# A change to a kernel

A Trainium2 kernel in raw Bass. Each change is traced through the code before it is run; then its result is given, and at the end why.

## The inputs

From the reference program:

~~~python
kernel_name = 'mk_flamingo_gated_d2_seqx_r8_30edf2'
~~~

The reference program's inputs, by name, type and shape:

~~~text
x: float32 [8, 256, 256]
ctx_1024: float32 [8, 64, 128]
g_xattn: float32 [2]
g_ffn: float32 [2]
L0_xattn_Wq: float32 [256, 2048]
L0_xattn_Wk: float32 [128, 2048]
L0_xattn_Wv: float32 [128, 2048]
L0_xattn_Wo: float32 [2048, 256]
L0_xattn_gq: float32 [128]
L0_xattn_gk: float32 [128]
L0_ffn_router_weight: float32 [64, 256]
L0_ffn_e_bias: float32 [64]
L0_ffn_w_gate: float32 [64, 256, 88]
L0_ffn_w_up: float32 [64, 256, 88]
L0_ffn_w_down: float32 [64, 88, 256]
L0_ffn_sh_gate: float32 [256, 88]
L0_ffn_sh_up: float32 [256, 88]
L0_ffn_sh_down: float32 [88, 256]
L1_xattn_Wq: float32 [256, 256]
L1_xattn_bq: float32 [256]
L1_xattn_Wk: float32 [128, 256]
L1_xattn_bk: float32 [256]
L1_xattn_Wv: float32 [128, 256]
L1_xattn_bv: float32 [256]
L1_xattn_Wkv_dca: float32 [128, 512]
L1_xattn_bkv_dca: float32 [512]
L1_xattn_qn_w: float32 [16]
L1_xattn_qn_b: float32 [16]
L1_xattn_kn_w: float32 [16]
L1_xattn_kn_b: float32 [16]
L1_xattn_kn_dca_w: float32 [16]
L1_xattn_kn_dca_b: float32 [16]
L1_xattn_Wo: float32 [256, 256]
L1_xattn_bo: float32 [256]
L1_ffn_gate_weight: float32 [8, 256]
L1_ffn_gate_up_weights: float32 [8, 352, 256]
L1_ffn_down_weights: float32 [8, 256, 176]
L1_ffn_shared_gate_up: float32 [704, 256]
L1_ffn_shared_down: float32 [256, 352]
~~~

## The kernel

This version passes the check below. Parts that the changes do not touch are left out, as marked.

~~~python
from contextlib import ExitStack
import concourse.bass as bass
from concourse import mybir
F32 = mybir.dt.float32
F32R = mybir.dt.float32r
I32 = mybir.dt.int32
ACT = mybir.ActivationFunctionType
ALU = mybir.AluOpType
AX = mybir.AxisListType
P = 128
B, SQ, DIM = 8, 256, 256
SKV, CDIM = 64, 128
# ... lines 13 to 15 left out
NG = NT // G
C = DIM // P
H0, D0 = 16, 128
# ... lines 19 to 25 left out
FC = -(-W1 // P)
# ... lines 27 to 29 left out
class Ring:
    def __init__(self, banks, full, free):
        self.banks, self.full, self.free = banks, full, free
    def end(self):
        return RingEnd(self)
class RingEnd:
    def __init__(self, ring):
        self.ring, self.base, self.even, self.k = ring, 0, 0, 0
    def at(self, before, each=0, i=0):
# ... lines 39 to 41 left out
        pos, bank = self.base + self.k, self.ring.banks[(self.even + self.k) % len(self.ring.banks)]
        self.k += 1
        return pos, bank
    def fill(self, pe):
        pos, bank = self._take()
        if not (isinstance(pos, int) and pos < len(self.ring.banks)):
            pe.wait_ge(self.ring.free, pos - len(self.ring.banks) + 1)
        return bank
    def read(self, eng):
        pos, bank = self._take()
        eng.wait_ge(self.ring.full, pos + 1)
        return bank
    def evacuated(self, eng, back=1):
        eng.wait_ge(self.ring.free, self.base + self.k - back + 1)
# ... lines 56 to 59 left out
        self.eng, self.sem, self.base, self.k = eng, sem, 0, 0
# ... lines 61 to 66 left out
    def wait(self, k=None):
        self.eng.wait_ge(self.sem, self.base + (self.k if k is None else k))
def flamingo(nc, a, out, stages=4):
    with ExitStack() as ctx:
        def sb(name, shape, dt=F32, scope=ctx):
            return scope.enter_context(nc.sbuf_tensor(name, shape, dt))
        def sem(name):
            return ctx.enter_context(nc.semaphore(name))
        bank = [ctx.enter_context(nc.psum_tensor(f"bank{n}", [P, 512], F32)) for n in range(8)]
        q_ring = Ring([bank[0], bank[1]], sem("q_full"), sem("q_free"))
        s_ring = Ring([bank[2], bank[3]], sem("s_full"), sem("s_free"))
# ... lines 78 to 89 left out
        same = ExitStack()
        xnT = sb("xnT", [P, C, G * P], scope=same)
        same.close()
# ... lines 93 to 104 left out
        before = sb("before", [P, 8, 8])
# ... lines 106 to 115 left out
        part = [soft[:, n // 4, (n % 4) * 256:(n % 4 + 1) * 256] for n in range(16)]
        ctx_rows = sb("ctx_rows", [P, CDIM])
        gqk = sb("gqk", [P, 2])
        gscale = sb("gscale", [P, 1])
        first = ExitStack()
        loaded = ExitStack()
        wq = sb("wq", [P, C, H0 * D0], scope=loaded)
        loaded.close()
# ... lines 124 to 139 stand in the diff
        prob = soft[:, 0, :]
        ksb = soft[:, 1:3, :].rearrange("p j (h d) -> p (j h) d", d=D0)
        ksq = attnT[:].rearrange("p b h t -> p (b h) t")
        kstat = sb("kstat", [P, 2, H0], scope=first)
        kT = sb("kT", [P, H0, P], scope=first)
        vw = sb("vw", [P, 2, 8, DIM], scope=first)
        qvar = sb("qvar", [P, G * H0], scope=first)
        rq = sb("rq", [P, G * H0], scope=first)
        first.close()
        rows = ExitStack()
        xw = sb("xw", [P, 2, G, ROW], scope=rows)
        y2_rows = sb("y2_rows", [P, 2, K0 * DIM], scope=rows)
        y2_sum = sb("y2_sum", [P, 2, DIM], scope=rows)
        keyT = sb("keyT", [P, T // 2], scope=rows)
        rows.close()
        gu_hi = sb("gu_hi", [P, 2 * G * ROW + 2 * K0 * DIM + 2 * DIM + T // 2], F32R)[:, 0:C * 5 * 4 * F1].rearrange(
            "p (c e g n) -> p c e g n", c=C, e=5, g=2)
        second = ExitStack()
        sh_g = sb("sh_g", [I0, G * P], scope=second)
        sh_h = sb("sh_h", [I0, G * P], scope=second)
        w_gu = sb("w_gu", [P, 4, 2, C, 2 * I0], scope=second)
        w_dn = sb("w_dn", [I0, 4, 2, DIM], scope=second)
        xg = sb("xg", [P, 4, 2, ROW], scope=second)
        xgT = sb("xgT", [P, 2, 2, C, P], scope=second)
        act_g = sb("act_g", [I0, 2, 2 * P], scope=second)
        act_h = sb("act_h", [I0, 2, 2 * P], scope=second)
        y = sb("y", [P, 4, 2, DIM], scope=second)
        src_now = sb("src_now", [P, 4, 2], I32, scope=second)
        dst_now = sb("dst_now", [P, 4, 2], I32, scope=second)
        second.close()
        loaded = ExitStack()
        gu1 = sb("gu1", [P, C, 5, 2, 2 * F1], scope=loaded)
        loaded.close()
# ... lines 173 to 183 left out
        heads = ExitStack()
        qk1_sq = sb("qk1_sq", [P, QK, D1], scope=heads)
        q1T = sb("q1T", [P, C, G * P], scope=heads)
        heads.close()
# ... lines 188 to 192 left out
        k_blocks = sb("k_blocks", [P, 2, C, 8, SKV])
# ... lines 194 to 196 left out
        ctx1T = sb("ctx1T", [P, 2, 3 * SKV])
# ... lines 198 to 202 left out
        bo1 = sb("bo1", [1, DIM])
        qn = sb("qn", [P, 2, D1])
        kn = sb("kn", [P, 2, D1])
        table = nc.dram_tensor("table", (T + 1, ROW), F32, kind="Internal").ap()
        y2 = nc.dram_tensor("y2", (K0 * T + E0 * CAP, DIM), F32, kind="Internal").ap()
        const_ready = sem("const_ready")
        ident_zero = sem("ident_zero")
        x_loaded = sem("x_loaded")
# ... lines 211 to 217 stand in the diff
        dve_chain = sem("dve_chain")
        wait_done, pe_wait_done, pool_wait_done = sem("wait_done"), sem("pe_wait_done"), sem("pool_wait_done")
        xn_ready = sem("xn_ready")
        kn_ready = sem("kn_ready")
        q2_ready = sem("q2_ready")
        q2_split = sem("q2_split")
        wq_rounded = sem("wq_rounded")
        wq_split = sem("wq_split")
# ... lines 226 to 268 left out
        c1_full = sem("c1_full")
        c1_ready = sem("c1_ready")
        w_rounded = sem("w_rounded")
        w_split = sem("w_split")
        xn_rounded = sem("xn_rounded")
        xn_split = sem("xn_split")
        gate_shifted = sem("gate_shifted")
        gate_exp = sem("gate_exp")
# ... lines 277 to 284 stand in the diff
        QR, SR, TR, TRF = 2, 2, 4, 3
        Q3, S3, T3 = Q2 + QR * NG, S2 + SR * NG, T2 + TR * NG + 1
        NQ = E0 // 8
        Q4, S4, T4 = Q3 + 4 * NQ, S3 + 4 * NQ, T3 + 4 * NQ
        QA, SA, TA = 4, 8, 18
        W3 = 8 + 2 * 6
        TF = 6
        Q5, S5, T5 = Q4 + QA * NG, S4 + SA * NG, T4 + TA * NG
        QM, SM, TM, TMF = 20, 20, 20, 4
        block = ctx.enter_context(nc.Block())
        @block.sync
        def _(sp):
# ... lines 297 to 305 stand in the diff
                           T_PREP + T_STEP * (m - 2) - T_HEADS + 2)
                sp.dma_start(ctx_rows[:], ctx_d[m * P:(m + 1) * P, :]).then_inc(ctx_loaded, 16)
            sp.wait_ge(zero_ready, 1)
            for n in range(NT):
                sp.dma_start(y2[n * P * K0:(n + 1) * P * K0, :].rearrange("(p k) d -> p k d", p=P),
                             zeros[:, 0:DIM].unsqueeze(1).to_broadcast([P, K0, DIM])).then_inc(zeroed, 16)
            sp.dma_start(table[T:T + 1, :], zeros[0:1, 0:ROW]).then_inc(table_stored, 16)
            table_d = table[0:T, :].rearrange("(n p) r -> p n r", p=P)
            with sp.Fori(0, NG) as i:
# ... lines 315 to 321 left out
            for e in done1.values():
# ... lines 323 to 333 left out
            for b0 in (0, SKV):
                sp.dma_start(bkv1[b0:b0 + MAIN, :], a["L1_bkv_main"].partition_broadcast(MAIN)).then_inc(w3_loaded, 16)
                sp.dma_start(bkv1[b0 + MAIN:b0 + SKV, :], a["L1_xattn_bkv_dca"].partition_broadcast(
                    SKV - MAIN)).then_inc(w3_loaded, 16)
                for n, name in enumerate(("w", "b")):
                    sp.dma_start(kn[b0:b0 + MAIN, n, :], a["L1_xattn_kn_" + name].partition_broadcast(MAIN)).then_inc(
                        w3_loaded, 16)
                    sp.dma_start(kn[b0 + MAIN:b0 + SKV, n, :], a["L1_xattn_kn_dca_" + name].partition_broadcast(
                        SKV - MAIN)).then_inc(w3_loaded, 16)
# ... lines 343 to 345 left out
            with sp.Fori(1, NQ) as i:
# ... lines 347 to 361 left out
            def next_context(i):
                sp.wait_ge(t_ring.full, T4 + 1 if i is first_group else T4 + TF + TA * (i - 1) + 1)
# ... lines 364 to 369 left out
            full = (FC - 1) * P
            sp.dma_start(dn1[:, 0:FC - 1, :], a["L1_down"][0:full, :].rearrange("(f p) n -> p f n", p=P)).then_inc(
                w4_loaded, 16)
            sp.dma_start(dn1[0:W1 - full, FC - 1, :], a["L1_down"][full:W1, :]).then_inc(w4_loaded, 16)
            sp.dma_start(gate1[:], a["L1_gateT"].rearrange("(c p) e -> p c e", p=P)).then_inc(w4_loaded, 16)
            with sp.Fori(1, NG - 1) as i:
# ... lines 376 to 382 left out
        def _(pool):
# ... lines 384 to 392 left out
            pool.affine_select(out=before[:], in_=before[:], compare_op=ALU.is_gt, fill=0.0,
                               base=0, pattern=[[1, 8], [-1, 8]], channel_multiplier=0).then_inc(r_const, 1)
            pool.affine_select(out=ident[:], in_=ident[:], compare_op=ALU.not_equal, fill=1.0,
# ... lines 396 to 401 left out
            with pool.Fori(0, NG) as i:
# ... lines 403 to 426 left out
            with pool.Fori(0, NQ - 1) as i:
                experts(i, False)
            experts(NQ - 1, True)
            def combine(i):
                for j in range(G):
                    r, base = y2_rows[:, j % 2], 4 * (G * (i - 2) + j)
                    pool.wait_ge(y2_loaded[j % 2], 16 * (2 * i + j // 2 + 1))
                    for n, half in enumerate((4 * DIM, 2 * DIM, DIM)):
                        pool.tensor_tensor(r[:, 0:half], r[:, 0:half], r[:, half:2 * half],
# ... lines 436 to 451 left out
            def key_blocks(i):
                pool.wait_ge(t_ring.free, T4 + TA * i + (TF - 2 if i is first_group else 0))
                for b in range(2):
                    for c in range(C):
                        pool.tensor_tensor(
                            k_blocks[:, b, c], k1T[:, c, b * SKV:(b + 1) * SKV].unsqueeze(1).to_broadcast([P, 8, SKV]),
                            head_mask[:].unsqueeze(2).to_broadcast([P, 8, SKV]), ALU.mult).then_inc(k_blocks_ready, 1)
# ... lines 459 to 462 left out
            pool.affine_select(out=head_mask[:], in_=head_mask[:], compare_op=ALU.is_ge, fill=0.0, base=0,
                               pattern=[[-D1, 8]], channel_multiplier=1).then_inc(mask_step, 1)
            pool.wait_ge(mask_step, 2)
            pool.affine_select(out=head_mask[:], in_=head_mask[:], compare_op=ALU.is_ge, fill=0.0, base=D1 - 1,
# ... lines 467 to 472 left out
            with pool.Fori(1, NG - 1) as i:
# ... lines 474 to 479 left out
        def _(dve):
            qr = q_ring.end()
# ... lines 482 to 522 left out
                    dve.tensor_scalar(xn[:, j, :], x[:, G * i + j, :], mv[:, j, 0:1], rstd[:, j:j + 1],
                                      ALU.subtract, ALU.mult).then_inc(xn_ready, 1)
            def normed(i, eps):
                row_stats(i)
                row_roots(eps)
                row_apply(i)
            NORMED_CHAIN = 2 * G + 1 + ROOT_CHAIN
            def keys_in():
# ... lines 531 to 540 stand in the diff
                ch.wait()
                ch.add(dve.tensor_reduce(kstat[:, 0, :], ksq[:], AX.X, ALU.add))
                ch.wait()
                ch.add(dve.tensor_scalar(kstat[:, 0, :], kstat[:, 0, :], 1.0 / D0, EPS0, ALU.mult, ALU.add))
                ch.wait()
                inverse_root(kstat[:, 1, :], kstat[:, 0, :], H0)
                dve.tensor_tensor(ksb[:], ksb[:], over_head(kstat[:, 1, :], D0), ALU.mult).then_inc(kn_ready, 1)
            def over(v):
                return v.unsqueeze(2).to_broadcast([P, H0, SKV])
# ... lines 550 to 559 left out
            def softmax_pieces(i, par):
                def tile(j):
                    return raw[:, par, j, :].rearrange("p (h k) -> p h k", h=H0)
# ... lines 563 to 578 left out
                def divide(j, before):
                    if before is not None:
                        dve.wait_ge(t_ring.full, before)
# ... lines 582 to 586 left out
            keys_in()
            dve.wait_ge(gqk_loaded, 32)
            dve.scalar_tensor_tensor(out=gscale[:], in0=gqk[:, 0:1], scalar=float(D0) ** -0.5,
                                     in1=gqk[:, 1:2], op0=ALU.mult, op1=ALU.mult).then_inc(gqk_ready, 1)
            key_norm(1)
# ... lines 592 to 596 left out
            for g in range(4):
                dve.wait_ge(wq_rounded, g + 1)
                w = slice(512 * g, 512 * (g + 1))
                dve.tensor_tensor(wq_lo[:, :, w], wq[:, :, w], wq_hi[:, :, w], ALU.subtract).then_inc(wq_split, 1)
            def step(i, first_, last):
                qr.at(Q_PREP, Q_STEP, i)
                ch.at(PREP_CHAIN + STEP_CHAIN * i - (0 if first_ else SOFT_CHAIN))
                by_norm, maximum, shift, sums, divide = softmax_pieces(i - 1, (i + 1) % 2)
                t0 = T_PREP + T_STEP * i - T_HEADS + (0 if last else 2)
# ... lines 606 to 611 left out
                if not first_:
                    dve.wait_ge(s_ring.free, S_PREP + S_STEP * (i - 1) + 8)
                for h in range(H0):
                    dve.tensor_copy(qT[:, h % 3, :], qr.read(dve)[:]).then_inc(q_ring.free, 1)
# ... lines 616 to 621 left out
                                piece(j)
                    if h == 12 and not last:
                        row_stats(i + 1)
                    if h == 15 and not last:
                        row_roots(EPS0)
                dve.wait_ge(q_norm, 2 * i + 1)
                dve.tensor_copy(n_rows[:], n_bank[0:H0, :]).then_inc(n_copied, 1)
                if not last:
# ... lines 630 to 641 stand in the diff
                assert first_ or last or ch.k == STEP_CHAIN, (ch.k, STEP_CHAIN)
            dve.wait_ge(gates_ready, 1)
            dve.wait_ge(x_rest_loaded, 16)
            step(0, True, False)
            with dve.Fori(1, NG - 1) as i:
                step(i, False, False)
            step(NG - 1, False, True)
            normed(0, EPS0)
            def shared_product(i):
                qr.at(Q2, QR, i)
                for half in range(2):
                    dve.wait_ge(s_ring.free, S2 + SR * i + half + 1)
                    h = slice(half * 2 * P, (half + 1) * 2 * P)
                    dve.tensor_tensor(sh_h[:, h], sh_g[:, h], qr.read(dve)[0:I0, 0:2 * P],
                                      ALU.mult).then_inc(q_ring.free, 1)
            dve.wait_ge(s_ring.free, S_PREP + S_STEP * (NG - 1) + 8)
            by_norm, maximum, shift, sums, divide = softmax_pieces(NG - 1, (NG - 1) % 2)
            T_LAST = T2 - T_HEADS + TRF
# ... lines 660 to 702 left out
            for e in done1.values():
# ... lines 704 to 706 left out
            def route(i, last):
                ch.at(ROUTE_BASE + ROUTE_CHAIN * i)
                dve.wait_ge(t_ring.free, T2 + TRF + TR * i)
# ... lines 710 to 758 left out
                for half in range(2):
                    dve.tensor_tensor(keys2[:, :, half, :], tiles(t1), tiles(sel), ALU.mult).then_inc(key_ready, 1)
# ... lines 761 to 777 left out
            with dve.Fori(0, NG - 1) as i:
# ... lines 779 to 781 left out
            dve.wait_ge(t_ring.free, T2 + TR * NG)
# ... lines 783 to 808 left out
            def experts(i, last):
                qr.at(Q3, 4, i)
                for q in range(4):
                    if not (last and q):
                        stage_source(i + (q + 3) // 4, (q + 3) % 4)
                    dve.wait_ge(s_ring.free, S3 + 4 * i + q + 1)
                    b = qr.read(dve)
                    dve.tensor_tensor(act_h[:, q % 2, :], act_g[:, q % 2, :], b[0:I0, 0:2 * P],
                                      ALU.mult).then_inc(q_ring.free, 1)
# ... lines 818 to 827 left out
            with dve.Fori(1, NQ - 1) as i:
                experts(i, False)
            experts(NQ - 1, True)
            def project_keys(par):
                b = qr.read(dve)[:].rearrange("p (s h d) -> p s h d", s=2, h=H1)
                bias = bkv1[:].rearrange("p (s h d) -> p s h d", s=2, h=H1)
                def values(o, bt, v_):
                    rows = slice(o * SKV, (o + 1) * SKV)
                    return dve.tensor_tensor(
                        v_blocks[rows, par, bt, :, o, :], v_[rows].rearrange("p (q o) d -> p q o d", o=2)[:, :, o, :],
                        bias[rows, 1].rearrange("p (q o) d -> p q o d", o=2)[:, :, o, :], ALU.add)
                for o in range(2):
                    values(o, o, b[:, 1])
                dve.tensor_tensor(qk1[:, G * H1:QK, :], b[:, 0], bias[:, 0], ALU.add).then_inc(q_ring.free, 1)
                b = qr.read(dve)[:, 0:DIM].rearrange("p (h d) -> p h d", h=H1)
                values(0, 1, b)
                values(1, 0, b).then_inc(q_ring.free, 1)
            def project_queries():
                for half in range(2):
                    dve.tensor_tensor(
                        qk1[:, 2 * half * H1:2 * (half + 1) * H1, :].rearrange("p (j h) d -> p j (h d)", j=2),
                        qr.read(dve)[:].rearrange("p (j n) -> p j n", j=2),
                        bq1[:].unsqueeze(1).to_broadcast([P, 2, DIM]), ALU.add).then_inc(q_ring.free, 1)
            def centre(i):
                qr.evacuated(dve)
# ... lines 853 to 876 left out
            SPANS = ((0, MAIN), (MAIN, SKV))
# ... lines 878 to 880 left out
            def soft2_front(i, j):
                dve.wait_ge(s_ring.free, S4 + SA * i + 2 * j + 2)
# ... lines 883 to 910 left out
            def attention(i, norm, last):
                ch.at(ATT_BASE + FRONT_CHAIN + NORMED_CHAIN + ATT_CHAIN * i)
                qr.at(Q4 + QA, QA, i)
# ... lines 914 to 967 left out
            qr.at(Q4)
# ... lines 969 to 994 left out
            with dve.Fori(0, NG - 2) as i:
# ... lines 996 to 1018 left out
            def products(i, j):
                for p in range(5):
                    dve.wait_ge(s_ring.free, S5 + SM * i + 5 * j + p + 1)
                    b = qr.read(dve)
# ... lines 1023 to 1028 left out
                    ins.then_inc(q_ring.free, 1)
            def mixture(i, last):
                ch.at(MIX_BASE + MIX_CHAIN * i)
                qr.at(Q5, QM, i)
# ... lines 1033 to 1057 left out
            with dve.Fori(0, NG - 1) as i:
# ... lines 1059 to 1062 left out
        def _(act):
            sr, tr, qr = s_ring.end(), t_ring.end(), q_ring.end()
            act.dma_start(gates[:, 0:2], a["g_xattn"].partition_broadcast(P)).then_inc(gates_loaded, 16)
            act.dma_start(gates[:, 2:4], a["g_ffn"].partition_broadcast(P)).then_inc(gates_loaded, 16)
# ... lines 1067 to 1072 left out
            def context_in(par):
                act.activation(ctxK[:], tr.read(act)[:, 0:P], ACT.Copy).then_inc(t_ring.free, 1)
                b = tr.read(act)
                act.activation(ctxV[:, par, 0:P], b[:, 0:P], ACT.Copy)
                act.activation(ctxV[:, par, P:P + SKV], b[:, 0:SKV], ACT.Copy).then_inc(t_ring.free, 1)
            def keys_in():
                for g in range(4):
                    act.activation(kT[:, 4 * g:4 * g + 4, :], tr.read(act)[:].rearrange(
                        "p (h k) -> p h k", h=4), ACT.Copy, scale=gscale[:]).then_inc(t_ring.free, 1)
            def values_in():
                for p in range(8):
                    b = sr.read(act)
                    lo = vw[0:SKV, :, p, :]
                    act.activation(lo, b[0:SKV, :].rearrange("p (b n) -> p b n", b=2), ACT.Copy)
                    act.activation(vw[SKV:P, 0, p, :], b[SKV:P, DIM:2 * DIM], ACT.Copy)
                    act.activation(vw[SKV:P, 1, p, :], b[SKV:P, 0:DIM], ACT.Copy).then_inc(s_ring.free, 1)
            def exponential(i, j, par):
                act.wait_ge(shifted, G * i + j + 1)
                v = raw[:, par, j, :]
                act.activation(v, v, ACT.Exp).then_inc(exp_done, 1)
            def attn_out(j):
                for g in range(2):
                    act.activation(attnT[:, j % 2, 4 * g:4 * g + 4, :], tr.read(act)[:].rearrange(
                        "p (h t) -> p h t", h=4), ACT.Copy).then_inc(t_ring.free, 1)
            def tokens_in():
                for c in range(C):
                    b = tr.read(act)
# ... lines 1100 to 1115 stand in the diff
                tr.at(T_PREP - (0 if first_ else T_HEADS), T_STEP, i)
                if not last:
                    context_in((i + 1) % 2)
                def scores_out(pair):
                    b = sr.read(act)
                    act.activation(raw[:, i % 2, :, 2 * pair * SKV:2 * (pair + 1) * SKV],
                                   b[:].rearrange("p (j n) -> p j n", j=G), ACT.Copy).then_inc(s_ring.free, 1)
                exps, outs = {2: 0, 3: 1, 8: 2, 12: 3}, {5: 0, 8: 1, 12: 2, 15: 3}
                for h in range(H0):
                    qr.skip(1)
                    qr.evacuated(act)
# ... lines 1127 to 1137 left out
                values_in()
                if not last:
                    tokens_in()
                    keys_in()
            step(0, True, False)
            with act.Fori(1, NG - 1) as i:
                step(i, False, False)
            step(NG - 1, False, True)
            def route_front(i):
                sr.at(S2, SR, i)
                for c in range(C):
                    act.activation(xnT[:, c, :], tr.read(act)[:], ACT.Copy).then_inc(t_ring.free, 1)
                act.wait_ge(table_stored, 16 * i if i is not first_group else 16)
                act.activation(xw[:, i % 2, :, 0:DIM], xn[:], ACT.Copy)
                act.activation(sigs[:, i % 2, :], tr.read(act)[:, 0:G * E0], ACT.Sigmoid).then_inc(t_ring.free, 1)
                if i is not first_group:
                    act.wait_ge(q_ring.free, Q2 + QR * i)
                for half in range(2):
                    act.activation(sh_g[:, half * 2 * P:(half + 1) * 2 * P], sr.read(act)[0:I0, 0:2 * P],
                                   ACT.Silu).then_inc(s_ring.free, 1)
            first_group = 0
            exponential(NG - 1, 0, (NG - 1) % 2)
            tr.at(T2 - T_HEADS)
# ... lines 1161 to 1166 left out
            for e in done1.values():
                act.wait_ge(e, 1)
            def route(i, half, last):
                tr.at(T2 + TRF, TR, i)
                if not last:
                    route_front(i + 1)
                rows = slice(half * E0, (half + 1) * E0)
                act.activation(keyT[rows, bass.ds(G * P * (i - half * (NG // 2)), G * P)], tr.read(act)[rows, :],
                               ACT.Copy).then_inc(t_ring.free, 1)
            with act.Fori(0, NG // 2) as i:
                route(i, 0, False)
            with act.Fori(NG // 2, NG - 1) as i:
                route(i, 1, False)
            route(NG - 1, 1, True)
            tr.at(T2 + TR * NG)
            act.activation(slotsT[:], tr.read(act)[:, 0:E0], ACT.Copy).then_inc(t_ring.free, 1)
            def transposed(q):
                act.activation(xgT[:, q % 2], tr.read(act)[:].rearrange(
                    "p (e c t) -> p e c t", e=2, c=C), ACT.Copy).then_inc(t_ring.free, 1)
            def experts(i, last):
                tr.at(T3 + 1, 4, i)
                sr.at(S3, 4, i)
                for q in range(4):
                    act.activation(act_g[:, q % 2, :], sr.read(act)[0:I0, 0:2 * P],
                                   ACT.Silu).then_inc(s_ring.free, 1)
# ... lines 1192 to 1195 left out
            with act.Fori(0, NQ - 1) as i:
                experts(i, False)
            experts(NQ - 1, True)
            def front(i):
                b = tr.read(act)
                for kind, (lo, hi) in enumerate(((0, MAIN), (MAIN, SKV))):
                    dst = ctx1T[:, kind, :].rearrange("p (b k) -> p b k", b=3)
                    src = b[:, 0:P].rearrange("p (b k) -> p b k", b=2)
                    act.activation(dst[:, 0:2, lo:hi], src[:, :, lo:hi], ACT.Copy)
                    ins = act.activation(dst[:, 2, lo:hi], src[:, 0, lo:hi], ACT.Copy)
                ins.then_inc(t_ring.free, 1)
                for c in range(C):
                    act.activation(xnT[:, c, :], tr.read(act)[:], ACT.Copy).then_inc(t_ring.free, 1)
# ... lines 1209 to 1211 left out
            def keys1_in():
                act.activation(k1T[:], tr.read(act)[:, 0:C * P].rearrange("p (c t) -> p c t", c=C),
                               ACT.Copy).then_inc(t_ring.free, 1)
            def queries1_in():
                for c in range(C):
                    act.activation(q1T[:, c, :], tr.read(act)[:], ACT.Copy).then_inc(t_ring.free, 1)
            def scores_in(i):
                for j in range(G):
                    for c in range(C):
                        act.activation(soft[:, j, c * 512:(c + 1) * 512], sr.read(act)[:], ACT.Copy,
                                       scale=float(D1) ** -0.5).then_inc(s_ring.free, 1)
            def mixture_front():
                for c in range(C):
                    b = tr.read(act)
                    act.activation(xnT_hi[:, c, :], b[:], ACT.Copy)
                    act.activation(xnT[:, c, :], b[:], ACT.Copy).then_inc(t_ring.free, 1)
                act.drain().then_inc(xn_rounded, 1)
                for half in range(2):
                    act.activation(logits[:, half * 2 * E1:(half + 1) * 2 * E1], tr.read(act)[:, 0:2 * E1],
                                   ACT.Copy).then_inc(t_ring.free, 1)
# ... lines 1232 to 1234 left out
            def attention(i, last):
                sr.at(S4 + SA, SA, i)
# ... lines 1237 to 1242 left out
                def attn_out(j):
                    for g in range(2):
                        act.activation(attnT[:, j % 2, 4 * g:4 * g + 4, :], tr.read(act)[:].rearrange(
                            "p (h t) -> p h t", h=4), ACT.Copy).then_inc(t_ring.free, 1)
                def context_out(j):
                    act.activation(c1T[:, j % 2], tr.read(act)[:, 0:DIM].rearrange("p (c t) -> p c t", c=C),
                                   ACT.Copy).then_inc(t_ring.free, 1)
                def round_weights(p):
                    act.activation(gu_hi[:, :, p], gu1[:, :, p], ACT.Copy).then_inc(w_rounded, 1)
# ... lines 1252 to 1284 left out
            sr.at(S4)
# ... lines 1286 to 1291 left out
            with act.Fori(0, NG - 1) as i:
                attention(i, False)
            attention(NG - 1, True)
            def mixture(i, last):
                sr.at(S5, SM, i)
                tr.at(T5 + TMF, TM, i)
                def silu(j):
                    for p in range(5):
                        b = sr.read(act)
                        act.wait_ge(q_ring.free, Q5 + QM * i + 5 * j + p - 1)
                        act.activation(sg[:, (j + p) % 2, :], b[:, 0:2 * F1], ACT.Silu).then_inc(s_ring.free, 1)
                def act_out(j):
                    for g in range(4):
                        n = min(4, FC - 4 * g)
                        act.activation(attn_flat[:, 4 * g:4 * g + n, :], tr.read(act)[:, 0:n * P].rearrange(
                            "p (f t) -> p f t", f=n), ACT.Copy).then_inc(t_ring.free, 1)
# ... lines 1308 to 1321 left out
            with act.Fori(0, NG - 1) as i:
# ... lines 1323 to 1325 left out
        def _(pe):
            qr, sr, tr = q_ring.end(), s_ring.end(), t_ring.end()
            def context_in(m):
                pe.wait_ge(ctx_loaded, 16 * (m + 1))
                for _ in range(2):
                    pe.transpose(tr.fill(pe)[:, 0:P], ctx_rows[:], ident[:]).then_inc(t_ring.full, 1)
            def keys():
                for g in range(4):
                    pe.matmul(qr.fill(pe)[:], ctxK[:], wk[:, 512 * g:512 * (g + 1)],
                              start=True, stop=True).then_inc(q_ring.full, 1)
            def transpose_keys(m):
                pe.wait_ge(kn_ready, m + 1)
                for g in range(4):
                    b = tr.fill(pe)
# ... lines 1340 to 1361 stand in the diff
                for c in range(C):
                    b = tr.fill(pe)
                    for j in range(G):
                        mm = pe.transpose(b[:, j * P:(j + 1) * P], xn[:, j, c * P:(c + 1) * P], ident[:])
                    mm.then_inc(t_ring.full, 1)
                tr.evacuated(pe)
            pe.wait_ge(const_ready, 2)
            context_in(0)
            tr.evacuated(pe)
# ... lines 1371 to 1377 stand in the diff
                    b = tr.fill(pe)
                    for k in range(4):
                        at = (4 * g + k) * P
                        mm = pe.transpose(b[:, k * P:(k + 1) * P], prob[:, at:at + P], ident[:])
                    mm.then_inc(t_ring.full, 1)
            def output(i, j):
                tr.evacuated(pe)
                pe.wait_ge(o_read, G * i + j + 2)
# ... lines 1386 to 1389 left out
            def step(i, first_, last):
                qr.at(Q_PREP, Q_STEP, i)
                sr.at(S_PREP, S_STEP, i)
                tr.at(T_PREP - (0 if first_ else T_HEADS), T_STEP, i)
# ... lines 1394 to 1397 left out
                def scores(h, done):
                    qr.evacuated(pe, done - h)
                    pe.wait_ge(q2_split, H0 * i + h + 1)
                    place = [(h ^ 1) if j >= 2 else h for j in range(G)]
                    for half in range(2):
                        at, row = slice(half * 2 * P, (half + 1) * 2 * P), place[2 * half]
                        for n, v in enumerate((q2_hi, q2_lo)):
                            mm = pe.matmul(n_bank[0:H0, at], band_r[:, H0 - 1 - row:2 * H0 - 1 - row],
                                           v[:, h % 3, at], start=(h == half == n == 0),
                                           stop=(h == H0 - 1 and half == n == 1))
                    if h == H0 - 1:
                        mm.then_inc(q_norm, 1)
                    if h % 2 == 0:
                        s_bank[0] = sr.fill(pe)
                    for j in range(G):
                        at = (2 * j + place[j] % 2) * SKV
                        mm = pe.matmul(s_bank[0][:, at:at + SKV], qT[:, h % 3, j * P:(j + 1) * P],
                                       kT[:, h, (j // 2) * SKV:(j // 2 + 1) * SKV], start=True, stop=True)
                    if h % 2:
                        mm.then_inc(s_ring.full, 1)
                turns, outs = {5: 0, 8: 1, 12: 2, 15: 3}, {6: 0, 9: 1, 13: 2}
                for h in range(H0):
                    b = qr.fill(pe)
# ... lines 1421 to 1424 left out
                    for n, (w, v, c) in enumerate(terms):
                        mm = pe.matmul(b[:], w[:, c, h * D0:(h + 1) * D0], v[:, c, :],
                                       start=(n == 0), stop=(n == len(terms) - 1))
                    mm.then_inc(q_ring.full, 1)
# ... lines 1429 to 1439 left out
                    keys()
                pe.wait_ge(n_copied, i + 1)
                pe.sem_inc(pe_wait_done, 1)
                for j in range(G):
                    mm = pe.transpose(n_bank[:, j * H0:(j + 1) * H0], n_rows[:, j * P:(j + 1) * P],
                                      ident[0:H0, 0:H0])
                mm.then_inc(q_norm, 1)
                values(i % 2)
# ... lines 1448 to 1457 stand in the diff
                qr.at(Q2, QR, i)
                sr.at(S2, SR, i)
                transpose_xn(NG + i)
                b = tr.fill(pe)
                for j in range(G):
                    for c in range(C):
                        mm = pe.matmul(b[:, j * E0:(j + 1) * E0], xnT[:, c, j * P:(j + 1) * P], rwT[:, c, :],
                                       start=(c == 0), stop=(c == C - 1))
                mm.then_inc(t_ring.full, 1)
                for half in range(2):
                    for ring, end, o in ((s_ring, sr, 0), (q_ring, qr, I0)):
                        b = end.fill(pe)
                        for c in range(C):
                            mm = pe.matmul(b[0:I0, 0:2 * P], sh_gu[:, c, o:o + I0],
                                           xnT[:, c, half * 2 * P:(half + 1) * 2 * P], start=(c == 0),
                                           stop=(c == C - 1))
                        mm.then_inc(ring.full, 1)
            pe.wait_ge(r_loaded, 64)
            tr.at(T2 - T_HEADS)
# ... lines 1477 to 1481 left out
            def route(i, last):
                tr.at(T2 + TRF, TR, i)
                if not last:
                    route_front(i + 1)
                pe.wait_ge(q_ring.free, Q2 + QR * (i + 1))
# ... lines 1487 to 1491 left out
                b = tr.fill(pe)
# ... lines 1493 to 1495 left out
                mm.then_inc(t_ring.full, 1)
            with pe.Fori(0, NG - 1) as i:
                route(i, False)
            route(NG - 1, True)
            tr.at(T2 + TR * NG)
            pe.wait_ge(slots_ready, 1)
            pe.transpose(tr.fill(pe)[:, 0:E0], slots[:], ident[0:E0, 0:E0]).then_inc(t_ring.full, 1)
            def transpose_rows(i, q):
                pe.wait_ge(xg_loaded[q], 32 * (i + 1))
                b = tr.fill(pe)
# ... lines 1506 to 1509 left out
                mm.then_inc(t_ring.full, 1)
            def experts(i, last):
                qr.at(Q3, 4, i)
                sr.at(S3, 4, i)
                tr.at(T3 + 1, 4, i)
                for q in range(4):
                    pe.wait_ge(w_loaded[q], 32 * (i + 1))
                    tr.evacuated(pe)
                    for ring, end, o in ((s_ring, sr, 0), (q_ring, qr, I0)):
                        b = end.fill(pe)
# ... lines 1520 to 1523 left out
                        mm.then_inc(ring.full, 1)
                    if not (last and q == 3):
                        transpose_rows(i + (q + 1) // 4, (q + 1) % 4)
                    qr.evacuated(pe)
# ... lines 1528 to 1540 left out
            with pe.Fori(1, NQ - 1) as i:
# ... lines 1542 to 1544 left out
            def front(i):
                pe.wait_ge(ctx_loaded, 16 * (NG + i + 1))
                pe.transpose(tr.fill(pe)[:, 0:P], ctx_rows[:], ident[:]).then_inc(t_ring.full, 1)
                if i is not first_group:
                    transpose_xn(2 * NG + i)
                else:
                    tr.evacuated(pe)
                for swapped in range(2):
                    b = qr.fill(pe)[:, 0:DIM] if swapped else qr.fill(pe)[:]
                    for kind in range(2):
                        w = wkv1[:, kind, :]
                        mm = pe.matmul(b, ctx1T[:, kind, swapped * SKV:swapped * SKV + P],
                                       w[:, DIM:2 * DIM] if swapped else w, start=(kind == 0), stop=(kind == 1))
                    mm.then_inc(q_ring.full, 1)
                if i is first_group:
                    transpose_xn(2 * NG + i)
            def project_queries():
                for half in range(2):
                    b = qr.fill(pe)
                    for k in range(2):
                        j = 2 * half + k
# ... lines 1566 to 1568 left out
                    mm.then_inc(q_ring.full, 1)
            def keys1(i):
                pe.wait_ge(k1_ready, i + 1)
                b = tr.fill(pe)
# ... lines 1573 to 1576 left out
                mm.then_inc(t_ring.full, 1)
            def queries1(i):
                pe.wait_ge(q1_ready, i + 1)
                for c in range(C):
                    b = tr.fill(pe)
# ... lines 1582 to 1585 left out
                    mm.then_inc(t_ring.full, 1)
            def scores1(i):
                pe.wait_ge(t_ring.free, T4 + TF + TA * i)
                pe.wait_ge(k_blocks_ready, 4 * (i + 1))
                for j in range(G):
                    for c in range(C):
                        pe.matmul(sr.fill(pe)[:], q1T[:, c, j * P:(j + 1) * P],
                                  k_blocks[:, j // 2, c].rearrange("p h k -> p (h k)"), start=True,
                                  stop=True).then_inc(s_ring.full, 1)
            def mixture_front(i):
                transpose_xn(3 * NG + i)
                for half in range(2):
                    b = tr.fill(pe)
                    for k in range(2):
                        j = 2 * half + k
# ... lines 1601 to 1603 left out
                    mm.then_inc(t_ring.full, 1)
            def attention(i, last):
                qr.at(Q4 + QA, QA, i)
                sr.at(S4 + SA, SA, i)
# ... lines 1608 to 1614 left out
                def transpose_attn(j):
                    pe.wait_ge(attn_ready, NT + 2 * (G * i + j) + 2)
                    for g in range(2):
                        b = tr.fill(pe)
# ... lines 1619 to 1621 left out
                        mm.then_inc(t_ring.full, 1)
                    place["a", j] = tr.k
                def contexts(j):
                    tr.evacuated(pe, tr.k - place["a", j] + 1)
# ... lines 1626 to 1631 left out
                def transpose_context(j):
                    pe.wait_ge(c1_ready, G * i + j + 1)
                    b = tr.fill(pe)
                    for c in range(C):
                        mm = pe.transpose(b[:, c * P:(c + 1) * P], c1[:, j % 2, c * P:(c + 1) * P], ident[:])
                    mm.then_inc(t_ring.full, 1)
                    place["c", j] = tr.k
                def output(j):
                    tr.evacuated(pe, tr.k - place["c", j] + 1)
# ... lines 1641 to 1669 left out
            qr.at(Q4)
            sr.at(S4)
# ... lines 1672 to 1677 left out
            with pe.Fori(0, NG - 1) as i:
                attention(i, False)
            attention(NG - 1, True)
            def mixture(i, last):
                qr.at(Q5, QM, i)
                sr.at(S5, SM, i)
                tr.at(T5 + TMF, TM, i)
                def gates_ups(j):
                    for p in range(5):
                        for o, (ring, end) in enumerate(((s_ring, sr), (q_ring, qr))):
                            b = end.fill(pe)
# ... lines 1689 to 1693 left out
                            mm.then_inc(ring.full, 1)
                def down(j):
                    pe.wait_ge(q_ring.free, Q5 + QM * i + 5 * (j + 1))
                    for g in range(4):
                        b = tr.fill(pe)
# ... lines 1699 to 1702 left out
                        mm.then_inc(t_ring.full, 1)
                    pe.wait_ge(o_read, G * (3 * NG + i) + j + 1)
                    for f in range(FC):
                        n = min(P, W1 - f * P)
                        if f % 4 == 0:
                            tr.evacuated(pe, 4 - f // 4)
# ... lines 1709 to 1716 left out
                down(1)
                gates_ups(3)
                if not last:
                    mixture_front(i + 1)
                down(2)
                down(3)
            attn_flat = attnT[:].rearrange("p b f t -> p (b f) t")
            pe.wait_ge(w_split, 5)
# ... lines 1725 to 1731 stand in the diff
        "L1_xattn_kn_b", "L1_xattn_kn_dca_w", "L1_xattn_kn_dca_b", "L1_xattn_Wo", "L1_xattn_bo"]
def kernel(**inputs):
    import numpy as np
    import concourse.bacc as bacc
    from concourse.bass_utils import run_bass_kernel_spmd as run
# ... lines 1737 to 1742 stand in the diff
    gu = np.asarray(inputs["L1_ffn_gate_up_weights"]).reshape(E1, 2, F1, DIM)
    shared = np.asarray(inputs["L1_ffn_shared_gate_up"]).reshape(2, 2, F1, DIM).transpose(1, 0, 2, 3)
    gu = np.concatenate([gu, shared], axis=0).reshape(5, 2, 2, F1, DIM)
    laid_out["L1_gu"] = gu.transpose(4, 0, 2, 1, 3).reshape(DIM, 5, 2, 2 * F1)
    down = np.asarray(inputs["L1_ffn_down_weights"]).transpose(0, 2, 1).reshape(E1 * F1, DIM)
    laid_out["L1_down"] = np.concatenate([down, np.asarray(inputs["L1_ffn_shared_down"]).T], axis=0)
    for name, parts in (("L1_kv_main", ("L1_xattn_Wk", "L1_xattn_Wv")), ("L1_bkv_main", ("L1_xattn_bk", "L1_xattn_bv"))):
        kv = np.concatenate([np.asarray(inputs[p]) for p in parts], axis=-1)
        laid_out[name] = kv.reshape(-1, H1, 2, D1).transpose(0, 2, 1, 3).reshape(kv.shape)
    laid_out["L1_gateT"] = np.asarray(inputs["L1_ffn_gate_weight"]).T
    for name, v in laid_out.items():
        v = np.ascontiguousarray(v)
# ... lines 1755 to 1760 left out
~~~

## The check

Each version is built for the chip and then run in the instruction-level simulator with its race detector on. The run must end, and the outputs must be finite and agree with the reference within bounds. A version can fail by a data race, a semaphore race, a deadlock, NaN or inf, wrong values, a read of memory that it has not written, or a refusal by the build. The simulator fills memory that was never written with NaN and refuses most reads of bytes that still belong to an earlier tile.

## Change 1, to the kernel above

~~~diff
--- before.py
+++ after.py
@@ -124,16 +124,14 @@
         wq_lo = sb("wq_lo", [P, C, H0 * D0], F32R, scope=first)
         wq_hi = sb("wq_hi", [P, C, H0 * D0], F32R, scope=first)
         wk = sb("wk", [P, H0 * D0], scope=first)
-        wv = sb("wv", [P, H0 * D0], scope=first)
+        wvT = sb("wvT", [D0, H0, CDIM], scope=first)
         wo = sb("wo", [P, H0, DIM], scope=first)
+        wvo = wo
         ctxK = sb("ctxK", [P, P], scope=first)
         ctxV = sb("ctxV", [P, 2, 3 * SKV], scope=first)
         raw = sb("raw", [P, 2, G, H0 * SKV], scope=first)
         qT = sb("qT", [P, 3, G * P], scope=first)
         xnT_top = sb("xnT_top", [P, C, G * P], F32R, scope=first)
-        values_space = ExitStack()
-        vT = sb("vT", [P, H0, P], scope=values_space)
-        values_space.close()
         q2_hi = sb("q2_hi", [P, 3, G * P], F32R, scope=first)
         q2_lo = sb("q2_lo", [P, 3, G * P], F32R, scope=first)
         q2 = [soft[:, 3, 0:512], soft[:, 3, 512:1024]]
@@ -211,7 +209,8 @@
         x_rest_loaded = sem("x_rest_loaded")
         gates_loaded = sem("gates_loaded")
         gates_ready = sem("gates_ready")
-        wk_loaded, wq_loaded, wv_loaded, wo_loaded = (sem(f"{w}_loaded") for w in ("wk", "wq", "wv", "wo"))
+        wk_loaded, wq_loaded, wv_loaded = (sem(f"{w}_loaded") for w in ("wk", "wq", "wv"))
+        wo_loaded = [sem(f"wo_loaded{n}") for n in range(2)]
         gqk_loaded = sem("gqk_loaded")
         gqk_ready = sem("gqk_ready")
         ctx_loaded = sem("ctx_loaded")
@@ -277,8 +276,8 @@
         x_d = a["x"].rearrange("b t d -> (b t) d").rearrange("(n p) d -> p n d", p=P)
         out_d = out.rearrange("b t d -> (b t) d").rearrange("(n p) d -> p n d", p=P)
         ctx_d = a["ctx_1024"].rearrange("b s c -> (b s) c")
-        Q_PREP, Q_STEP = 4, 24
-        S_PREP, S_STEP = 0, 16
+        Q_PREP, Q_STEP = 4, 20
+        S_PREP, S_STEP = 8, 16
         T_PREP, T_STEP = 8, 16
         T_HEADS = 8
         Q2, S2, T2 = Q_STEP * NG, S_STEP * NG, T_STEP * NG
@@ -297,9 +296,11 @@
             sp.dma_start(x[:, 0:G, :], x_d[:, 0:G, :]).then_inc(x_loaded, 16)
             sp.dma_start(ctx_rows[:], ctx_d[0:P, :]).then_inc(ctx_loaded, 16)
             sp.dma_start(wk[:], a["L0_xattn_Wk"]).then_inc(wk_loaded, 16)
+            wo_d = a["L0_xattn_Wo"].rearrange("(h p) n -> p h n", p=P)
+            sp.dma_start(wvT[:], a["L0_xattn_WvT"]).then_inc(wv_loaded, 16)
+            sp.dma_start(wo[:, 0:H0 // 2], wo_d[:, 0:H0 // 2]).then_inc(wo_loaded[0], 16)
             sp.dma_start(wq[:], a["L0_xattn_Wq"].rearrange("(c p) n -> p c n", p=P)).then_inc(wq_loaded, 16)
-            sp.dma_start(wv[:], a["L0_xattn_Wv"]).then_inc(wv_loaded, 16)
-            sp.dma_start(wo[:], a["L0_xattn_Wo"].rearrange("(h p) n -> p h n", p=P)).then_inc(wo_loaded, 16)
+            sp.dma_start(wo[:, H0 // 2:H0], wo_d[:, H0 // 2:H0]).then_inc(wo_loaded[1], 16)
             sp.dma_start(x[:, G:NT, :], x_d[:, G:NT, :]).then_inc(x_rest_loaded, 16)
             for m in range(1, NG):
                 sp.wait_ge(t_ring.full, 2 if m == 1 else T_PREP + 2 if m == 2 else
@@ -531,10 +532,6 @@
                 for g in range(4):
                     dve.tensor_copy(ksb[:, 4 * g:4 * g + 4, :], qr.read(dve)[:].rearrange(
                         "p (h d) -> p h d", h=4)).then_inc(q_ring.free, 1)
-            def values_in():
-                for g in range(4):
-                    dve.tensor_copy(vT[:, 4 * g:4 * g + 4, :], qr.read(dve)[:].rearrange(
-                        "p (h d) -> p h d", h=4)).then_inc(q_ring.free, 1)
             def key_norm(back):
                 qr.evacuated(dve, back)
                 ch.add(dve.tensor_tensor(ksq[:], ksb[:], ksb[:], ALU.mult))
@@ -630,12 +627,11 @@
                     keys_in()
                 if not first_:
                     out(3)
-                values_in()
                 dve.wait_ge(q_norm, 2 * i + 2)
                 ch.add(dve.tensor_scalar(qvar[:], n_bank[:, 0:G * H0], 1.0 / D0, EPS0, ALU.mult, ALU.add))
                 if not last:
                     row_apply(i + 1)
-                    key_norm(5)
+                    key_norm(1)
                     split_tokens(i + 1)
                 ch.wait()
                 inverse_root(rq[:], qvar[:], G * H0)
@@ -1100,16 +1096,22 @@
                     act.activation(xnT_top[:, c, :], b[:], ACT.Copy)
                     act.activation(xnT[:, c, :], b[:], ACT.Copy).then_inc(t_ring.free, 1)
                 act.drain().then_inc(xnT_rounded, 1)
+            def fold_in(half):
+                for p in range(4 * half, 4 * half + 4):
+                    act.activation(wvo[:, 2 * p:2 * p + 2, :], sr.read(act)[:].rearrange("p (o n) -> p o n", o=2),
+                                   ACT.Copy).then_inc(s_ring.free, 1)
             context_in(0)
             tokens_in()
             act.wait_ge(gates_loaded, 32)
             act.activation(gates[:], gates[:], ACT.Tanh).then_inc(gates_ready, 1)
-            act.wait_ge(gqk_ready, 1)
-            keys_in()
+            fold_in(0)
             act.wait_ge(wq_loaded, 16)
             for g in range(4):
                 w = slice(512 * g, 512 * (g + 1))
                 act.activation(wq_hi[:, :, w], wq[:, :, w], ACT.Copy).then_inc(wq_rounded, 1)
+            act.wait_ge(gqk_ready, 1)
+            keys_in()
+            fold_in(1)
             def step(i, first_, last):
                 qr.at(Q_PREP, Q_STEP, i)
                 sr.at(S_PREP, S_STEP, i)
@@ -1340,22 +1342,22 @@
                     for k in range(4):
                         mm = pe.transpose(b[:, k * P:(k + 1) * P], ksb[:, 4 * g + k, :], ident[:])
                     mm.then_inc(t_ring.full, 1)
-            def values(par):
-                for g in range(4):
-                    b = qr.fill(pe)
-                    for k in range(4):
-                        h = 4 * g + k
-                        at = SKV * (h % 2)
-                        mm = pe.matmul(b[:, k * P:(k + 1) * P], wv[:, h * D0:(h + 1) * D0],
-                                       ctxV[:, par, at:at + P], start=True, stop=True)
-                    mm.then_inc(q_ring.full, 1)
-                for p in range(8):
-                    if p % 2 == 0:
-                        qr.evacuated(pe, 4 - p // 2)
+            def fold(half):
+                if half == 0:
+                    pe.wait_ge(wv_loaded, 16)
+                pe.wait_ge(wo_loaded[half], 16)
+                for p in range(4 * half, 4 * half + 4):
                     b = sr.fill(pe)
                     for o in range(2):
-                        mm = pe.matmul(b[:, o * DIM:(o + 1) * DIM], vT[:, 2 * p + o, :], wo[:, 2 * p + o, :],
+                        mm = pe.matmul(b[:, o * DIM:(o + 1) * DIM], wvT[:, 2 * p + o, :], wo[:, 2 * p + o, :],
                                        start=True, stop=True)
+                    mm.then_inc(s_ring.full, 1)
+            def values(par):
+                for p in range(8):
+                    b = sr.fill(pe)
+                    for o in range(2):
+                        mm = pe.matmul(b[:, o * DIM:(o + 1) * DIM], ctxV[:, par, o * SKV:o * SKV + P],
+                                       wvo[:, 2 * p + o, :], start=True, stop=True)
                     mm.then_inc(s_ring.full, 1)
             def transpose_xn(m):
                 pe.wait_ge(xn_ready, G * (m + 1))
@@ -1371,7 +1373,9 @@
             pe.wait_ge(wk_loaded, 16)
             keys()
             transpose_xn(0)
+            fold(0)
             transpose_keys(0)
+            fold(1)
             def transpose_attn(i, j):
                 pe.wait_ge(attn_ready, G * i + j + 1)
                 for g in range(2):
@@ -1448,10 +1452,8 @@
                 if not last:
                     transpose_xn(i + 1)
                     transpose_keys(i + 1)
-            pe.wait_ge(wv_loaded, 16)
-            pe.wait_ge(wo_loaded, 16)
             step(0, True, False)
-            with pe.Fori(1, NG - 1) as i:
+            for i in range(1, NG - 1):
                 step(i, False, False)
             step(NG - 1, False, True)
             def route_front(i):
@@ -1725,7 +1727,7 @@
             with pe.Fori(0, NG - 1) as i:
                 mixture(i, False)
             mixture(NG - 1, True)
-_INS = ["x", "ctx_1024", "g_xattn", "g_ffn", "L0_xattn_Wq", "L0_xattn_Wk", "L0_xattn_Wv", "L0_xattn_Wo",
+_INS = ["x", "ctx_1024", "g_xattn", "g_ffn", "L0_xattn_Wq", "L0_xattn_Wk", "L0_xattn_Wo",
         "L0_xattn_gq", "L0_xattn_gk", "L0_ffn_e_bias", "L0_ffn_w_down", "L0_ffn_sh_down",
         "L1_xattn_Wq", "L1_xattn_bq",
         "L1_xattn_Wkv_dca", "L1_xattn_bkv_dca", "L1_xattn_qn_w", "L1_xattn_qn_b", "L1_xattn_kn_w",
@@ -1737,6 +1739,7 @@
     nc = bacc.Bacc("TRN2", target_bir_lowering=False, num_devices=1)
     arrays, args = {}, {}
     laid_out = {name: inputs[name] for name in _INS}
+    laid_out["L0_xattn_WvT"] = np.asarray(inputs["L0_xattn_Wv"]).reshape(CDIM, H0, D0).transpose(2, 1, 0)
     laid_out["L0_ffn_router_weightT"] = np.asarray(inputs["L0_ffn_router_weight"]).T
     laid_out["L0_ffn_w_gu"] = np.concatenate([inputs["L0_ffn_w_gate"], inputs["L0_ffn_w_up"]], axis=2)
     laid_out["L0_ffn_sh_gu"] = np.concatenate([inputs["L0_ffn_sh_gate"], inputs["L0_ffn_sh_up"]], axis=1)
~~~

### Trace

1. The diff, in order.
 - Buffers: `wv` becomes `wvT [D0, H0, CDIM]`. `wvo` is an alias of `wo`. `vT` and its scope go.
 - Semaphores: `wo_loaded` becomes a pair.
 - Constants: `Q_STEP` 24 to 20, `S_PREP` 0 to 8.
 - sync: loads `wvT` and `wo` in halves, before and after `wq`.
 - DVE: `values_in` goes, and `key_norm(5)` becomes `key_norm(1)`.
 - ACT: `fold_in(half)` reads the s ring (`bank[2]`, `bank[3]`) and writes `wvo`. `keys_in` moves after the `wq` rounding.
 - PE: `fold(half)` is added. `values` uses `ctxV` and `wvo`, with no q ring. Two load waits go. The middle `Fori` becomes a Python loop.
 - Host: `L0_xattn_WvT` is laid out.

2. Space. `wv` was 2048 fp32 per partition, 8 KiB. `wvT` is 16*128 fp32, also 8 KiB. `vT` shared its place with what follows `values_space.close()`. Nothing grows, so the later tiles of `first` keep their places.

3. Is the algebra right? The Trainium skill states that a matmul computes `lhsT.T @ rhs`. In `fold`, lhsT `wvT[:, h, :]` is [D0, CDIM] and rhs `wo[:, h, :]` is [D0, DIM], giving Wv_h·Wo_h as [CDIM, DIM]. The host's `.reshape(CDIM, H0, D0).transpose(2, 1, 0)` gives [D0, H0, CDIM]. In `values`, `ctxV[:, par, o*SKV:o*SKV+P]` is [CDIM, 128] against `wvo[:, 2p+o, :]`. The old slice began at `SKV * (h % 2)` with h = 2p+o, which is the same start. Each output is 2*256 fp32, one bank. The product agrees with the old one.

4. Can the in-place write of `wvo` overtake a read of `wo`? PE's pair p reads heads 2p and 2p+1, then increments `s_ring.full`. ACT's `sr.read(act)` for pair p waits for that and writes the same two heads. Later pairs read other heads. DMA writes precede through `pe.wait_ge(wo_loaded[half], 16)`. `wvT` is covered by `wv_loaded`. This closes.

5. Preparation, by hand. The s ring starts at base 0. PE `fold(0)`: positions 0 and 1 need no wait, 2 waits for free 1, 3 for free 2. ACT `fold_in(0)` reads positions 0..3 right after the gates. `transpose_keys(0)` needs `kn_ready` from DVE, which depends on PE `keys()`, already issued. `fold(1)`: positions 4..7 wait for free 3..6. ACT reaches `fold_in(1)` after `keys_in`, which is fed by `transpose_keys(0)`, before `fold(1)` on PE. Position 6 needs free 5, given by the first read of `fold_in(1)`. There is no cycle. The phase uses exactly 8 s positions, matching `S_PREP = 8`.

6. Does `values` see a complete `wvo`? In step 0, scores fill positions 8..15 and values 16..23. Position 9 already waits for free 8, so all eight fold copies are done before `values(0)`. The reuse of `ctxV[:, par]` by ACT's `context_in` in the next step follows `values_in`, whose eight reads wait for the matmuls that read it. This closes.

7. q counts. Preparation: 4 from `keys()`. A step: 16 heads and 4 keys, 20 in all; the last step has no keys. The end is 4 + 20*(NG-1) + 16 = 20*NG, and `Q2 = Q_STEP * NG` equals it. In the old code, 4 + 24*(NG-1) + 20 = 24*NG, also equal. With the four value reads removed, `key_norm(1)` waits for the last key read. Consistent.

8. t counts are untouched: `fold` and `fold_in` use no t position. Moving `keys_in` leaves ACT's t order as context, tokens, keys, as on PE.

9. s counts. A step takes 8 positions for scores (`if h % 2 == 0: s_bank[0] = sr.fill(pe)`) and 8 for `values(i % 2)`, which is unconditional on PE as is `values_in()` on ACT. Old end: 0 + 16*NG. New end: 8 + 16*NG. Does the following stage start there? The unchanged line is `Q2, S2, T2 = Q_STEP * NG, S_STEP * NG, T_STEP * NG`, so S2 = 16*NG. With 2048 rows in tiles of 128 and four tiles per group, NG = 4: S2 is 64, while the steps end at 72. Could a shorter last step absorb it, as for q? No: the last step drops only keys, context and tokens, none on the s ring. The mismatch stands, and S3, S4 and S5 are built on S2.

10. The consequence at `route_front(0)`. PE calls `sr.at(S2, SR, i)` and fills with the wait `free >= 64 - 2 + 1 = 63`. ACT calls the same `at`, and `sr.read(act)` waits for `full >= 65`. The body of `at` is left out, but the name and every use give base = before + each*i. `full` already stands at 72 after the last `values`. ACT's wait is therefore satisfied before PE issues the shared-expert gate matmuls into that bank. Their own increments are 73 and 74.

11. Does anything else order ACT's Silu read after those matmuls? ACT's preceding event is the Sigmoid, waiting for `t_ring.full` of the router transpose slot. PE issues that router product before the s matmuls, so its increment says nothing about them. `act.wait_ge(q_ring.free, ...)` is skipped for the first group. Nothing orders `act.activation(sh_g[...], sr.read(act)[0:I0, 0:2 * P], ACT.Silu)` against PE's writes of `bank[2]`. The offset of 8 is even, so both sides pick the same bank: a read and a write of one bank with no order. The Trainium skill says that a TensorE write and a ScalarE read of one bank and quadrant at once raise `PSUM_COLLISION`.

12. DVE has it too. `dve.wait_ge(s_ring.free, S2 + SR * i + half + 1)` is 65, met once ACT has finished `values_in` (free 72). `sh_h = sh_g * ...` then waits only for `q_ring.full`, which PE raises without ACT. From the second group on, `sh_g` may be read while ACT writes it. That is a second race, later than step 11.

13. Could it be a hang or a semaphore race instead? Every stale wait is 8 too low, so none blocks. One engine raises `full` here and only the threshold is wrong, so no two increments compete for one wait.

14. The Python loop on PE: `step` gets integers 1..NG-2, and `fill` accepts integer positions. Other engines keep `Fori` with the same trip counts. No fault there.

15. Weighing. The fold, its in-place copy and the q counts hold. The s ring's total grew by 8 and `S2` did not follow, so from the first shared-expert product onward the readers' waits are already met. ACT's Silu read of the s bank against PE's matmul is unordered on every schedule and is met first; stale `sh_g` and wrong values come behind it. The forecast is a data race.

Verdict before the run: it fails with a data race (chance of passing: 4 in 100).

### Result

The version failed with a data race.

~~~text
PsumBankConflict: PSUM bank conflict (core 0): Activation READ(bank2) and the earlier PE WRITE(bank2) both use PSUM bank 2, partitions 0-31, and nothing orders them: the earlier instruction is PE instruction #1322 and engine Activation is only synchronized with PE instructions through #1320.
Prior Instruction I-6821 :  PE Matmult out=[dt.float32@bank2_set:[[512, 88], [1, 256]]] in=[dt.float32@xnT_set+512:[[1024, 128], [1, 256]], dt.float32@sh_gu_set+176:[[352, 128], [1, 88]]] start_tensor_calc=False stop_tensor_calc=True tile_size=(128, 128) tile_position=(0, 0)  update:S[s_full]++1
Current Instruction I-4377 : ACT Activation wait:S[s_full]>=65 out=[dt.float32@sh_g_set:[[512, 88], [1, 256]]] in=[dt.float32@bank2_set:[[512, 88], [1, 256]], 0, 1, 0] func=ActivationFunctionType.Silu  update:S[s_free]++1
~~~

## Trying a fix

Step 9 found this, and step 10 the result: ACT's `S[s_full]>=65` is `S2 + 1` with `S2 = S_STEP * NG` = 64, although `S_PREP = 8` puts the steps' end at 72. PE #1322 writes `bank2`; Activation is ordered only through #1320. `S2` has to include `S_PREP`.

~~~diff
--- before.py
+++ after.py
@@ -281,5 +281,5 @@
         T_PREP, T_STEP = 8, 16
         T_HEADS = 8
-        Q2, S2, T2 = Q_STEP * NG, S_STEP * NG, T_STEP * NG
+        Q2, S2, T2 = Q_STEP * NG, S_PREP + S_STEP * NG, T_STEP * NG
         QR, SR, TR, TRF = 2, 2, 4, 3
         Q3, S3, T3 = Q2 + QR * NG, S2 + SR * NG, T2 + TR * NG + 1
~~~

With `S2` at 72, ACT's first Silu waits for `s_full` 73, the DVE product for `s_free` 73 and PE's fill for 71. S3, S4 and S5 follow from S2, and 72 keeps the bank parity. The q and t totals already close, and the preparation fold has no cycle. What remains is a left-out line with its own s count, or an ordering that the removed value reads used to give. Neither shows in the printed code, so a pass is likely. Chance of passing: 87 in 100.

The patched version passed the check.

The run confirms that moving `S2` to 72 orders the readers behind their matmuls in the check; the patched version was not run on a chip. The patch cures the fault: it adds no wait, but raises by the missing eight the s-ring thresholds that build on `S2`, those of PE's fills as well as those of the readers. It gives up no part of the change. The printed code shows no other base to mend, since `S3`, `S4` and `S5` build on `S2`. The doubt over left-out lines did not come true in this check.

## Why change 1 failed

A ring counts every fill, so the base of the next stage has to be the preparation plus all the steps. This follows from the code, where a reader waits for its own position plus one. Before the change `S_PREP` was 0, so `S_STEP * NG` was the true end. The Trainium skill's PSUM page says that TensorE and ScalarE on one bank and quadrant at once raise `PSUM_COLLISION` with wrong data, so a run on the chip could go wrong too (not run).

The trace in hindsight. Step 9 decided it, and step 11 named the very pair in the message, the Silu read of `bank2` against the gate matmul. Both findings hold. The reason that step 11 gives for the shared bank does not: PE and ACT pick the same bank because both call `at` with the same base, whether or not the offset is even. Step 9's four tiles per group rests on a left-out line for `G`, and step 10 infers the body of `at`; the printed threshold agrees with both.

The second race in step 12, DVE reading `sh_g` on a threshold already met, was not shown by a run of its own. In the patched version that threshold is 73, which `s_ring.free` reaches only with the first Silu's increment. The pass also settles, for the check, the doubts over the in-place fold, the q counts and the Python loop.

To carry over. When a change adds fills to a counted ring before a loop, recompute the base of the stage after the loop as preparation plus steps, less whatever the first and the last step skip. Do it ring by ring: here the q ring's last step drops four positions and the s ring's drops none.
